# A change to a kernel

A Trainium2 kernel in raw Bass. Each change is traced through the code before it is run; then its result is given, and at the end why.

## The inputs

From the reference program:

~~~python
kernel_name = 'mk_gps_d2_gnn_r8_571f91'
~~~

The reference program's inputs, by name, type and shape:

~~~text
x: float32 [6250, 256]
src: int32 [206250]
dst: int32 [206250]
L0_gnn_Wq: float32 [256, 256]
L0_gnn_bq: float32 [256]
L0_gnn_Wk: float32 [256, 256]
L0_gnn_bk: float32 [256]
L0_gnn_Wv: float32 [256, 256]
L0_gnn_bv: float32 [256]
L0_gnn_Wo: float32 [256, 256]
L0_gnn_bo: float32 [256]
L0_mix_W_qkv: float32 [256, 768]
L0_mix_b_qkv: float32 [768]
L0_mix_W_out: float32 [256, 256]
L0_mix_b_out: float32 [256]
L0_ffn_W1: float32 [256, 1024]
L0_ffn_b1: float32 [1024]
L0_ffn_Wg: float32 [1024, 8]
L0_ffn_bg: float32 [8]
L0_ffn_Wd: float32 [8, 1024, 256]
L0_ffn_bd: float32 [8, 256]
L1_gnn_W_left: float32 [512, 256]
L1_gnn_b_left: float32 [256]
L1_gnn_W_right: float32 [256, 256]
L1_mix_Wq: float32 [256, 256]
L1_mix_bq: float32 [256]
L1_mix_Wk: float32 [256, 256]
L1_mix_bk: float32 [256]
L1_mix_Wv: float32 [256, 256]
L1_mix_bv: float32 [256]
L1_mix_Wfc: float32 [256, 256]
L1_mix_bfc: float32 [256]
L1_ffn_W_gat: float32 [256, 16]
L1_ffn_att_src: float32 [4, 4]
L1_ffn_att_dst: float32 [4, 4]
L1_ffn_b_gat: float32 [16]
L1_ffn_ln_gamma: float32 [16]
L1_ffn_ln_beta: float32 [16]
L1_ffn_W1: float32 [4, 256, 512]
L1_ffn_b1: float32 [4, 512]
L1_ffn_W2: float32 [4, 512, 256]
L1_ffn_b2: float32 [4, 256]
L1_ffn_edge_index: int32 [2, 131072]
~~~

## The kernel

This version passes the check below. Parts that the changes do not touch are left out, as marked.

~~~python
from contextlib import ExitStack
import numpy as np
import concourse.bass as bass
from concourse import mybir
ALU = mybir.AluOpType
ACT = mybir.ActivationFunctionType
F32 = mybir.dt.float32
BF16 = mybir.dt.bfloat16
I32 = mybir.dt.int32
AX = mybir.AxisListType
P = 128
N = 6250
C = 256
NT = 50
NP = NT * P
KC = C // P
LN_EPS = 1e-5
# ... lines 18 to 23 left out
def after(eng, sem, t):
    wait_reg(eng, sem, t + 1 + PRIME)
def after_dma(eng, sem, t, per=1):
    wait_reg(eng, sem, (t + 1 + PRIME) * (16 * per))
def loaded(eng, sem, t, s, per=1, slots=2):
    wait_reg(eng, sem, (t - s) * (16 * per // slots) + 16 * per)
# ... lines 30 to 34 left out
    def start(self, t):
        self.base, self.k = t * self.per, 0
# ... lines 37 to 52 left out
def two_ahead(eng, head, tail, n=NT):
    head(0, 0)
    head(1, 1)
    with eng.Fori(0, n // 2 - 1) as j:
        head(2 * j + 2, 0)
        tail(2 * j, 0)
        head(2 * j + 3, 1)
        tail(2 * j + 1, 1)
    tail(n - 2, 0)
    tail(n - 1, 1)
def ring(eng, body, n=NT, slots=2, first=0):
    with eng.Fori(first // slots, n // slots) as j:
        for s in range(slots):
            body(slots * j + s, s)
def semaphores(nc, c, before="", after=""):
# ... lines 68 to 78 left out
def rows(ap, t):
    return ap[bass.ds(t * P, P), :] if not isinstance(t, int) else ap[t * P:(t + 1) * P, :]
def row_of(ap):
    return ap.rearrange("(a n) -> a n", a=1)
def prime(sp, sems, dma_sems=()):
# ... lines 84 to 87 left out
def constants(nc, k, x):
    with ExitStack() as c:
# ... lines 90 to 97 left out
        def _(pool):
# ... lines 99 to 101 left out
            pool.memset(k.neghalf[:], -0.5).then_inc(s_set, 1)
# ... lines 103 to 117 left out
        def _(dve):
            dve.wait_ge(s_iota, 3)
            dve.tensor_scalar(k.valid[:], node[:], float(N), None, ALU.is_lt).then_inc(s_mask, 1)
# ... lines 121 to 132 left out
def layernorm_dve(dve, link, xt, xn, st, mv, ve, rstd, var_ready, rstd_ready, xn_done, t, wait_xn_free):
    link(dve.bn_stats(st[:], xt))
    link(dve.bn_aggr(mv[:], st[:]))
    dve.tensor_scalar(ve[:], mv[:, 1:2], LN_EPS, None, ALU.add).then_inc(var_ready, 1)
    wait_xn_free()
    after(dve, rstd_ready, t)
    dve.tensor_scalar(xn, xt, mv[:, 0:1], rstd[:, 0:1], ALU.subtract, ALU.mult).then_inc(xn_done, 1)
    after(dve, xn_done, t)
# ... lines 141 to 146 left out
class LaneLists:
# ... lines 148 to 150 left out
    def __init__(self, nc, k, w, c, sem):
        self.k, self.w = k, w
        sb = lambda name, shape, dt=F32: c.enter_context(nc.sbuf_tensor("l_" + name, shape, dt))
# ... lines 154 to 159 left out
        self.set_done, self.in_done, self.dve_done = sem("l_set_done"), sem("l_in_done"), sem("l_dve_step")
# ... lines 161 to 164 left out
    def load(self, sp):
        k, full, rest = self.k, self.full, self.rest
        sp.wait_ge(self.set_done, 2)
        for tile, src in ((k.srci, self.w["src"]), (k.dsti, self.w["dst"])):
            sp.dma_start(tile[0:full, :], src[0:full * LA].rearrange("(p i) -> p i", i=LA)).then_inc(self.in_done, 16)
            sp.dma_start(tile[full:P, 0:rest], row_of(src[full * LA:EA])).then_inc(self.in_done, 16)
# ... lines 171 to 176 left out
    def pad(self, pool):
        pool.memset(self.k.srci[:], 0).then_inc(self.set_done, 1)
        pool.memset(self.k.dsti[:], N).then_inc(self.set_done, 1)
# ... lines 180 to 213 left out
def project_nodes(nc, k, w):
    W3 = 6 * C
    with ExitStack() as c:
        sb = lambda name, shape, dt=F32: c.enter_context(nc.sbuf_tensor(name, shape, dt))
# ... lines 218 to 221 left out
        xt = sb("xt", [P, 2, C])
        xn = sb("xn", [P, C])
        st, mv, ve, rstd = sb("st", [P, 6]), sb("mv", [P, 2]), sb("ve", [P, 1]), sb("rstd", [P, 1])
# ... lines 225 to 249 left out
        x_in = [sem("x_in0"), sem("x_in1")]
        var_ready, rstd_ready, xn_done = sem("var_ready"), sem("rstd_ready"), sem("xn_done")
# ... lines 252 to 254 left out
        q2_done, acc_done = sem("q2_done"), sem("acc_done")
# ... lines 256 to 287 left out
        def _(sp):
# ... lines 289 to 298 left out
            def store(t, s):
                after(sp, evac_done, t)
                sp.dma_start(rows(k.Q, t), allp[:, 0:C]).then_inc(stored_q, 16)
                sp.dma_start(rows(k.KV, t), allp[:, C:3 * C]).then_inc(stored_kv, 16)
                sp.dma_start(rows(k.MV, t)[:, C:2 * C], allp[:, 5 * C:6 * C]).then_inc(stored_m, 16)
                after(sp, q2_done, t)
                sp.dma_start(rows(k.MV, t)[:, 0:C], q2[:]).then_inc(stored_m, 16)
# ... lines 306 to 311 left out
        def _(pool):
            lists.pad(pool)
            def head(t, s):
                after(pool, xn_done, t - 2)
                pool.dma_start(xt[:, s, :], rows(k.XP, t)).then_inc(x_in[s], 16)
                after(pool, var_ready, t)
                pool.tensor_tensor(rstd[:], ve[:], k.neghalf[:], ALU.pow).then_inc(rstd_ready, 1)
            def tail(t, s):
                after(pool, sq_done, t)
                pool.tensor_tensor(q4[:], q4s[:], k.half[:], ALU.pow).then_inc(q4_done, 1)
            skewed(pool, head, tail)
            pool.wait_ge(norm_sb, 1)
            pool.tensor_tensor(cr[:], cn[:], k.half[:].to_broadcast([P, KC]), ALU.pow).then_inc(root_done, 1)
        @block.vector
        def _(dve):
            ln = Chain(dve, ln_step, 2)
# ... lines 328 to 399 left out
        def _(pe):
# ... lines 401 to 414 left out
            def tail(t, s, fill):
# ... lines 416 to 423 left out
                last.then_inc(acc_done, 1)
# ... lines 425 to 436 left out
class MixOutput:
    def __init__(self, nc, k, w, c, sem):
        self.k, self.w = k, w
        sb = lambda name, shape, dt=F32: c.enter_context(nc.sbuf_tensor("a_" + name, shape, dt))
        self.wout = sb("wout", [P, KC, C])
        self.bias, self.bias2 = sb("bias", [P, C]), sb("bias2", [P, C])
        self.mvt, self.xt = sb("mvt", [P, 2 * C]), sb("xt", [P, C])
# ... lines 444 to 446 left out
        self.w_in, self.t_in, self.bias_done, self.stored = sem("a_w_in"), sem("a_t_in"), sem("a_bias_done"), sem("a_stored")
# ... lines 448 to 456 left out
    def load(self, sp, t):
        after(sp, self.ps_T, t - 1)
        after_dma(sp, self.stored, t - 1)
        sp.dma_start(self.mvt[:], rows(self.k.MV, t)).then_inc(self.t_in, 16)
        sp.dma_start(self.xt[:], rows(self.k.XP, t)).then_inc(self.t_in, 16)
    def store(self, sp, t):
        after(sp, self.out_done, t)
        sp.dma_start(rows(self.k.X1M, t), self.xt[:]).then_inc(self.stored, 16)
# ... lines 465 to 468 left out
    def dve_step(self, dve, t):
        loaded(dve, self.t_in, t, 0, per=2, slots=1)
        dve.tensor_tensor(self.xt[:], self.xt[:], self.bias[:], ALU.add).then_inc(self.xb_done, 1)
        after(dve, self.xb_done, t)
        after(dve, self.ps_O, t)
        dve.tensor_tensor(self.xt[:], self.xt[:], self.psO[:, 0:C], ALU.add).then_inc(self.out_done, 1)
# ... lines 475 to 479 left out
        loaded(pe, self.t_in, t, 0, per=2, slots=1)
# ... lines 481 to 492 left out
        sb = lambda name, shape, dt=F32: c.enter_context(nc.sbuf_tensor(name + tag, shape, dt))
# ... lines 494 to 531 left out
def edge_attention(nc, k, w):
    scale = float(DK) ** -0.5
    D1, S1 = DK + 1, BLK + 1
    with ExitStack() as c:
        sb = lambda name, shape, dt=F32: c.enter_context(nc.sbuf_tensor(name, shape, dt))
# ... lines 537 to 553 left out
        set_done, dve_step, d_done, pv_done, a_done, s_done = (sem("e_" + n) for n in (
            "set_done", "dve_step", "d_done", "pv_done", "a_done", "s_done"))
        exp_done, cx_done, o1_done, o_done, stored = (sem("e_" + n) for n in (
            "exp_done", "cx_done", "o1_done", "o_done", "stored"))
# ... lines 558 to 568 left out
        def _(sp):
# ... lines 570 to 572 left out
            def fetch(b, s):
                after(sp, pv_done, b - 2)
                sp.dma_start(idx[:, s, 0, :], src_l[:, bass.ds(b * BLK, BLK)]).then_inc(idx_in[s], 16)
                sp.dma_start(idx[:, s, 1, :], dst_l[:, bass.ds(b * BLK, BLK)]).then_inc(idx_in[s], 16)
            def store(b, s):
                after(sp, o_done, b)
                sp.dma_start(pt[:, bass.ds(b * BLK, BLK), :], O[:]).then_inc(stored, 16)
            def pair(j, tile):
                if tile:
                    mix.load(sp, j)
                for s in range(2):
                    fetch(2 * j + 2 + s, s)
                    store(2 * j + s, s)
                if tile:
                    mix.store(sp, j)
# ... lines 588 to 590 left out
            store(NBA - 2, 0)
            store(NBA - 1, 1)
            after_dma(sp, stored, NBA - 1)
            after_dma(sp, mix.stored, NT - 1)
        @block.gpsimd
        def _(pool):
            def gather(b, s):
                loaded(pool, idx_in[s], b, s, per=2)
# ... lines 599 to 604 left out
            ring(pool, gather, n=NBA)
        @block.vector
        def _(dve):
            dve.memset(bias[:], -BIG).then_inc(set_done, 1)
            dve.memset(M[:], -BIG).then_inc(set_done, 1)
            dve.memset(CX[:], 0.0).then_inc(set_done, 1)
            dve.memset(A[:], 0.0).then_inc(set_done, 1)
            dve.wait_ge(set_done, 4)
            step = Chain(dve, dve_step, 8)
            mix.dve_start(dve)
            def body(b, s):
                step.start(b)
                loaded(dve, q_in[s], b, s, per=BLK)
                loaded(dve, kv_in[s], b, s, per=BLK)
# ... lines 619 to 621 left out
                step(dve.tensor_scalar(bias1[:], k.same[:, bass.ds(b * BLK, BLK)], -1.0, BIG, ALU.add, ALU.mult))
                step(dve.tensor_copy(bias[:, :, 1:S1], bias1[:].unsqueeze(1).to_broadcast([P, HEADS, BLK])))
# ... lines 624 to 627 left out
                dve.tensor_tensor(D[:, 0], S[:, :, 1:S1], M[:, :, 1:S1], ALU.subtract)
                step(dve.tensor_tensor(D[:, 1], M[:, :, 0:BLK], M[:, :, 1:S1], ALU.subtract))
# ... lines 630 to 633 left out
                dve.tensor_tensor(PV[:, 0:DK, :, 1:S1], kv[:, s, :, C:2 * C].rearrange("p j (d h) -> p d h j", h=HEADS),
                                  E[:, 0].unsqueeze(1).to_broadcast([P, DK, HEADS, BLK]), ALU.mult).then_inc(pv_done, 1)
# ... lines 636 to 648 left out
        def _(act):
            act.wait_ge(set_done, 4)
            def body(b, s):
                after(act, d_done, b)
                act.activation(E[:], D[:], ACT.Exp, scale=scale).then_inc(exp_done, 1)
                after(act, exp_done, b)
                act.activation(CX[:, :, :, 1:S1], E[:, 1].unsqueeze(1).to_broadcast([P, D1, HEADS, BLK]), ACT.Copy)\
                    .then_inc(cx_done, 1)
                after(act, a_done, b)
                after_dma(act, stored, b - 1)
                act.activation(O[:, :, 0:D1 * HEADS], A[:, :, :, 1:S1].rearrange("p d h j -> p j (d h)"), ACT.Copy)\
                    .then_inc(o1_done, 1)
                act.activation(O[:, :, D1 * HEADS:], M[:, :, 1:S1].rearrange("p h j -> p j h"), ACT.Copy).then_inc(o_done, 1)
# ... lines 662 to 672 left out
def join_lanes(nc, k, table, length, last_node, first_node, H, D1, scale, incoming, tag):
    W = (D1 + 1) * H if H else D1
    with ExitStack() as c:
        sb = lambda name, shape, dt=F32: c.enter_context(nc.sbuf_tensor(name + tag, shape, dt))
# ... lines 677 to 684 left out
        ends_in, step, exp_done, spread, turned, joined, stored, pool_set = (sem("j_" + n) for n in (
            "ends_in", "step", "exp_done", "spread", "turned", "joined", "stored", "pool_set"))
# ... lines 687 to 704 left out
        def _(dve):
# ... lines 706 to 713 left out
            for h in range(heads):
                if H:
# ... lines 716 to 721 left out
                    dve.tensor_scalar(X[:], X[:], mx[:, 0:1], None, ALU.subtract).then_inc(x_done, 1)
# ... lines 723 to 760 left out
class GatCount:
# ... lines 762 to 765 left out
        sb = lambda name, shape, dt=F32: c.enter_context(nc.sbuf_tensor("c_" + name, shape, dt))
# ... lines 767 to 776 left out
    def load(self, sp):
        for i in range(2):
            sp.dma_start(self.nat_i[:, i, :].rearrange("i (b p) -> i b p", p=P),
                         self.w["L1_ffn_edge_index"][i].rearrange("(b i p) -> i b p", i=P, p=P)).then_inc(self.nat_in, 16)
# ... lines 781 to 788 left out
    def pe_step(self, pe, b, s):
        after(pe, self.onehots, b)
        for j in range(self.HB):
            last = pe.matmul(self.psC[:], self.oh_lo[:, s, j, :], self.oh_hi[:, s, j, :], start=False, stop=False,
                             skip_group_check=True)
# ... lines 794 to 809 left out
    def dve_step(self, dve, b, s):
        k, HB = self.k, self.HB
        after(dve, self.counted, b - 2)
        dve.tensor_tensor(self.oh_lo[:, s], k.iota[:].unsqueeze(1).to_broadcast([P, HB, P]),
                          k.lo[:, bass.ds(b * HB, HB)].unsqueeze(2).to_broadcast([P, HB, P]), ALU.is_equal)
        dve.tensor_tensor(self.oh_hi[:, s], k.iota[:, 0:HG].unsqueeze(1).to_broadcast([P, HB, HG]),
                          k.hi[:, bass.ds(b * HB, HB)].unsqueeze(2).to_broadcast([P, HB, HG]), ALU.is_equal)\
# ... lines 817 to 820 left out
def attention_output(nc, k, w):
# ... lines 822 to 824 left out
    with ExitStack() as c:
        sb = lambda name, shape, dt=F32: c.enter_context(nc.sbuf_tensor(name, shape, dt))
# ... lines 827 to 830 left out
        xm = sb("b_xm", [P, 2, C])
# ... lines 832 to 843 left out
        x_in = [sem("b_x_in0"), sem("b_x_in1")]
        r_in = [sem("b_r_in0"), sem("b_r_in1")]
        idx_done, step, d_done, e_done, att_done, ps_T, sb_T, ps_O, out_done, stored = (
            sem("b_" + n) for n in ("idx_done", "step", "d_done", "e_done", "att_done", "ps_T", "sb_T", "ps_O",
                                    "out_done", "stored"))
# ... lines 849 to 852 left out
        def _(sp):
            prime(sp, [idx_done, d_done, e_done, att_done, ps_T, sb_T, ps_O, out_done] + count.primed(),
                  [(stored, 1)])
            count.load(sp)
            sp.dma_start(wo[:], w["L0_gnn_Wo"].rearrange("(a p) n -> p a n", p=P)).then_inc(w_in, 16)
            def load(t, s):
                after(sp, out_done, t - 2)
                sp.dma_start(xm[:, s, :], rows(k.X1M, t)).then_inc(x_in[s], 16)
            def store(t, s):
                after(sp, out_done, t)
                sp.dma_start(rows(k.X1, t), xo[:]).then_inc(stored, 16)
            two_ahead(sp, load, store)
            after_dma(sp, stored, NT - 1)
        @block.gpsimd
        def _(pool):
# ... lines 868 to 873 left out
            ring(pool, gather)
        @block.vector
        def _(dve):
            ch = Chain(dve, step, 5)
            def index(t, s):
                if not isinstance(t, int) or t >= 2:
                    loaded(dve, r_in[s], t - 2, s, per=2)
                dve.tensor_copy(idx[:, s, 0:1], k.pos_i[:, bass.ds(t, 1)])
                dve.tensor_copy(idx[:, s, 1:2], k.inc_i[:, bass.ds(t, 1)]).then_inc(idx_done, 1)
            def body(t, s):
                ch.start(t)
                loaded(dve, r_in[s], t, s, per=2)
                m = r[:, s, :, D1 * HEADS:]
                ch(dve.tensor_tensor(Mx[:], m[:, 0], m[:, 1], ALU.max))
                dve.tensor_tensor(D[:], m, Mx[:].unsqueeze(1).to_broadcast([P, 2, HEADS]), ALU.subtract).then_inc(d_done, 1)
                after(dve, e_done, t)
                v = r[:, s, :, 0:D1 * HEADS].rearrange("p g (d h) -> p g d h", h=HEADS)
                for g in range(2):
                    ins = dve.tensor_tensor(T[:, g], v[:, g], E[:, g].unsqueeze(1).to_broadcast([P, D1, HEADS]), ALU.mult)
                    ch(ins)
                ch(dve.tensor_tensor(U[:], T[:, 0], T[:, 1], ALU.add))
                ch(dve.reciprocal(rz[:], U[:, DK, :]))
                after(dve, ps_T, t - 1)
                dve.tensor_tensor(att[:].rearrange("p (d h) -> p d h", h=HEADS), U[:, 0:DK],
                                  rz[:].unsqueeze(1).to_broadcast([P, DK, HEADS]), ALU.mult).then_inc(att_done, 1)
                count.dve_step(dve, t, s)
                after(dve, ps_O, t)
                loaded(dve, x_in[s], t, s)
                after_dma(dve, stored, t - 1)
                dve.tensor_tensor(xo[:], xm[:, s, :], psO[:, 0:C], ALU.add).then_inc(out_done, 1)
                ch.end()
# ... lines 905 to 922 left out
        def _(act):
            def body(t, s):
                after(act, d_done, t)
                act.activation(E[:], D[:], ACT.Exp, scale=scale).then_inc(e_done, 1)
                after(act, ps_T, t)
                after(act, ps_O, t - 1)
                act.activation(aT[:], psT[:], ACT.Copy).then_inc(sb_T, 1)
            ring(act, body)
        @block.tensor
        def _(pe):
            pe.wait_ge(w_in, 16)
            def body(t, s):
                after(pe, att_done, t)
                after(pe, sb_T, t - 1)
                for a in range(KC):
                    last = pe.transpose(psT[:, a, :], att[:, a * P:(a + 1) * P], k.ident[:])
                last.then_inc(ps_T, 1)
                after(pe, sb_T, t)
                after(pe, out_done, t - 1)
                for a in range(KC):
                    last = pe.matmul(psO[:, 0:C], aT[:, a, :], wo[:, a, :], start=(a == 0), stop=(a == KC - 1))
                last.then_inc(ps_O, 1)
                count.pe_step(pe, t, s)
            count.pe_start(pe)
            ring(pe, body)
            for b in range(NT, count.blocks):
                count.pe_step(pe, b, b % 2)
class GatSort:
# ... lines 951 to 953 left out
        sb = lambda name, shape, dt=F32: c.enter_context(nc.sbuf_tensor("o_" + name, shape, dt))
# ... lines 955 to 1015 left out
    def prepare(self, dve, b, s):
        k, rk = self.k, self.rk
        rk.start(b)
        loaded(dve, self.db_in[s], b, s)
        after(dve, self.rank_done, b - 1)
        rk(dve.tensor_copy(self.dc[:], k.dcol[:, bass.ds(b * SB, SB)]))
# ... lines 1022 to 1025 left out
        dve.tensor_tensor(self.oh_lo[:, s], k.iota[:].unsqueeze(1).to_broadcast([P, SB, P]),
                          k.lo[:, bass.ds(b * SB, SB)].unsqueeze(2).to_broadcast([P, SB, P]), ALU.is_equal)
        dve.tensor_tensor(self.oh_hi[:, s], k.iota[:, 0:HG].unsqueeze(1).to_broadcast([P, SB, HG]),
                          k.hi[:, bass.ds(b * SB, SB)].unsqueeze(2).to_broadcast([P, SB, HG]), ALU.is_equal)\
# ... lines 1030 to 1045 left out
    def dve_step(self, dve, b, s):
# ... lines 1047 to 1056 left out
        dve.tensor_copy(self.pay[:, s], k.pair[:, bass.ds(b * SB, SB), :])
# ... lines 1058 to 1060 left out
    def fetch(self, act, b, s):
        after(act, self.hots_done, b - 2)
        after(act, self.dbf_done, b - 2)
        act.dma_start(self.db[:, s, :],
                      self.w["L1_ffn_edge_index"][1, bass.ds(b * SB * P, SB * P)].partition_broadcast(P))\
            .then_inc(self.db_in[s], 16)
    def convert(self, act, b, s):
        loaded(act, self.db_in[s], b, s)
# ... lines 1069 to 1085 left out
    def pe_step(self, pe, b, s):
# ... lines 1087 to 1092 left out
        pe.matmul(self.psC, self.k.ident[:], self.C_sb[:], start=True, stop=False, skip_group_check=True)
        for j in range(SB):
            last = pe.matmul(self.psC, self.oh_lo[:, s, j, :], self.oh_hi[:, s, j, :], start=False, stop=j == SB - 1,
                             skip_group_check=True)
        last.then_inc(self.counted, 1)
GT = 5
NG = NT // GT
GW = GT * P
HALF = GW // 2
def after_step(eng, sem, g, per, i):
    wait_reg(eng, sem, g * per + i + 1 + PRIME)
def routed_ffn(nc, k, w, second, x_in_dram, x_out_dram):
# ... lines 1105 to 1108 left out
    with ExitStack() as c:
        sb = lambda name, shape, dt=F32: c.enter_context(nc.sbuf_tensor(name + tag, shape, dt))
# ... lines 1111 to 1115 left out
        xg = sb("xg", [P, 2, GT, C])
        xn = sb("xn", [P, GT, C])
        xT = sb("xT", [P, KC, GW])
        H = sb("H", [P, MH, GW])
        st, mv = sb("st", [P, GT, 6]), sb("mv", [P, GT, 2])
        ve, rstd = sb("ve", [P, GT]), sb("rstd", [P, GT])
        gate = sb("gate", [P, 2, GT, EX])
        if not second:
            wg, bg = sb("wg", [P, MH, EX]), sb("bg", [P, EX])
            L, X8, oh, cand = (sb(n, [P, GT, EX]) for n in ("L", "X8", "oh", "cand"))
            mx, sm, pr, mn = (sb(n, [P, GT]) for n in ("mx", "sm", "pr", "mn"))
# ... lines 1127 to 1129 left out
        psL = psH[:, 1, HALF:HALF + GT * EX].rearrange("p (i e) -> p i e", e=EX)
        psY = c.enter_context(nc.psum_tensor("psY" + tag, [P, 2, 2, 512], F32))
        w_in, x_in = sem("w_in"), [sem("x_in0"), sem("x_in1")]
        var_ready, rstd_ready, xn_done, ln_step = sem("var_ready"), sem("rstd_ready"), sem("xn_done"), sem("ln_step")
        tp_done, tc_done, hp_done, h_done = sem("tp_done"), sem("tc_done"), sem("hp_done"), sem("h_done")
        lg_done, lx_done, le_done, gate_done, rt_step = (sem(n) for n in ("lg_done", "lx_done", "le_done", "gate_done", "rt_step"))
        y_done, yc_done, x_done, y_step, stored = (sem(n) for n in ("y_done", "yc_done", "x_done", "y_step", "stored"))
# ... lines 1137 to 1143 left out
        TR, HS, YS = len(rounds), 2 * MH, 2 * GT
        def group(ap, g):
            return ap[bass.ds(g * GW, GW), :].rearrange("(i p) c -> p i c", p=P)
        @block.sync
        def _(sp):
            prime(sp, [var_ready, rstd_ready, xn_done, tp_done, tc_done, hp_done, h_done, lg_done, lx_done, le_done,
                       gate_done, y_done, yc_done, x_done] + (sort.primed() if sort else []), [(stored, GT)])
# ... lines 1151 to 1168 left out
            def load(g, s):
                after_dma(sp, stored, g - 2, GT)
                sp.dma_start(xg[:, s], group(x_in_dram, g)).then_inc(x_in[s], 16)
            def store(g, s):
                after(sp, x_done, g)
                for i in range(GT):
                    if second and isinstance(g, int) and (g * GT + i + 1) * P > N:
                        left = N - (g * GT + i) * P
                        if left > 0:
                            sp.dma_start(x_out_dram[N - left:N, :], xg[0:left, s, i, :]).then_inc(stored, 16)
                    else:
                        sp.dma_start(x_out_dram[bass.ds(g * GW + i * P, P), :], xg[:, s, i, :]).then_inc(stored, 16)
            skewed(sp, load, store, n=NG)
            short = (NP - N) // P if second else 0
            sp.wait_ge(stored, 16 * GT * (NG + PRIME) - 16 * short)
# ... lines 1184 to 1186 left out
        rest = range(NG * BG, GatSort.blocks) if sort else ()
        def slot(g, n):
            return g * BG + n, n % 2
        def groups(body):
            def run(eng):
                with eng.Fori(0, NG // 2 - 1) as j:
                    body(2 * j, 0, True)
                    body(2 * j + 1, 1, True)
                body(NG - 2, 0, True)
                body(NG - 1, 1, False)
            return run
        @block.gpsimd
        def _(pool):
            def power(g):
                after(pool, var_ready, g)
                pool.tensor_tensor(rstd[:], ve[:], k.neghalf[:].to_broadcast([P, GT]), ALU.pow).then_inc(rstd_ready, 1)
            def body(g, s, more):
                for n in range(BG):
                    if n == 2 + NEXT and more:
                        power(g + 1)
                    sort.pool_step(pool, *slot(g, n))
                if not sort and more:
                    power(g + 1)
            if not second:
                pool.tensor_scalar(im[:], k.iota[:, 0:EX], float(-EX), None, ALU.add).then_inc(im_done, 1)
            power(0)
# ... lines 1213 to 1220 left out
        def _(dve):
            ln = Chain(dve, ln_step, 2)
            rt = Chain(dve, rt_step, 9)
            yc = Chain(dve, y_step, GT * (2 * EX - 2))
# ... lines 1225 to 1227 left out
            def bcast(ap):
                return ap.unsqueeze(2).to_broadcast([P, GT, EX])
            def norm(g, s):
                ln.start(g)
                loaded(dve, x_in[s], g, s)
                for i in range(GT):
                    last = dve.bn_stats(st[:, i, :], xg[:, s, i, :])
                ln(last)
                for i in range(GT):
                    last = dve.bn_aggr(mv[:, i, :], st[:, i, :])
                ln(last)
                ln.end()
                dve.tensor_scalar(ve[:], mv[:, :, 1], LN_EPS, None, ALU.add).then_inc(var_ready, 1)
                after_step(dve, tp_done, g, TR, -1)
                after(dve, rstd_ready, g)
                for i in range(GT):
                    last = dve.tensor_scalar(xn[:, i, :], xg[:, s, i, :], mv[:, i, 0:1], rstd[:, i:i + 1],
                                             ALU.subtract, ALU.mult)
                last.then_inc(xn_done, 1)
                after(dve, xn_done, g)
            def route(g, s):
                if second:
                    dve.tensor_copy(gate[:, s], k.gate[:, bass.ds(g * GT, GT), :]).then_inc(gate_done, 1)
# ... lines 1251 to 1254 left out
                rt(dve.tensor_tensor(L[:], psL, bg[:].unsqueeze(1).to_broadcast([P, GT, EX]), ALU.add))
                rt(dve.tensor_reduce(mx[:], L[:], AX.X, ALU.max))
                dve.tensor_tensor(X8[:], L[:], bcast(mx[:]), ALU.subtract).then_inc(lx_done, 1)
                rt(dve.tensor_tensor(oh[:], L[:], bcast(mx[:]), ALU.is_equal))
                rt(dve.tensor_tensor(cand[:], oh[:], im[:].unsqueeze(1).to_broadcast([P, GT, EX]), ALU.mult))
                rt(dve.tensor_reduce(mn[:], cand[:], AX.X, ALU.min))
                rt(dve.tensor_tensor(oh[:], im[:].unsqueeze(1).to_broadcast([P, GT, EX]), bcast(mn[:]), ALU.is_equal))
# ... lines 1262 to 1266 left out
            def body(g, s, more):
# ... lines 1268 to 1272 left out
                for i in range(GT):
# ... lines 1274 to 1304 left out
            def body(g, s, more):
                for r, (i0, n) in enumerate(rounds):
                    after_step(act, tp_done, g, TR, r)
                    if r == 0:
                        after_step(act, hp_done, g, HS, -1)
                    act.activation(xT[:, :, i0 * P:(i0 + n) * P].rearrange("p a (i n) -> p i a n", n=P), psT[:, 0:n], ACT.Copy)\
                        .then_inc(tc_done, 1)
                for m in range(MH):
                    if sort and m in breaks:
                        sort.act_step(act, *slot(g, breaks.index(m)))
                    for h in range(2):
                        after_step(act, hp_done, g, HS, 2 * m + h)
                        act.activation(H[:, m, h * HALF:(h + 1) * HALF], psH[:, h, 0:HALF], ACT.Gelu,
                                       bias=b1[:, m:m + 1]).then_inc(h_done, 1)
                if not second:
                    after(act, lx_done, g)
                    act.activation(X8[:], X8[:], ACT.Exp).then_inc(le_done, 1)
                for n in range(2, BG):
                    sort.act_step(act, *slot(g, n))
# ... lines 1324 to 1329 left out
        def _(pe):
            pe.wait_ge(w_in, 16 * (16 if second else 20))
            def body(g, s, more):
                after(pe, xn_done, g)
                for r, (i0, n) in enumerate(rounds):
                    after_step(pe, tc_done, g, TR, r - 1)
                    for i in range(n):
                        for a in range(KC):
                            last = pe.transpose(psT[:, i, a, :], xn[:, i0 + i, a * P:(a + 1) * P], k.ident[:])
# ... lines 1339 to 1350 left out
                if not second:
                    after(pe, lx_done, g - 1)
                    for i in range(GT):
                        for m in range(MH):
                            last = pe.matmul(psL[:, i, :], H[:, m, i * P:(i + 1) * P], wg[:, m, :],
                                             start=(m == 0), stop=(m == MH - 1))
                    last.then_inc(lg_done, 1)
                for i in range(GT):
                    for h in range(2):
                        after_step(pe, yc_done, g, YS, 2 * i + h - 2)
                        for b in range(2):
                            if second:
                                e = 2 * h + b
                                for m in range(4):
                                    last = pe.matmul(psY[:, h, b, 0:C], H[:, 4 * e + m, i * P:(i + 1) * P],
                                                     w2[:, 4 * e + m, :], start=(m == 0), stop=(m == 3))
                            else:
                                e = 4 * h + 2 * b
                                for m in range(MH):
                                    last = pe.matmul(psY[:, h, b, :], H[:, m, i * P:(i + 1) * P],
                                                     w2[:, m, e:e + 2, :].rearrange("p e n -> p (e n)"),
                                                     start=(m == 0), stop=(m == MH - 1))
                        last.then_inc(y_done, 1)
                        if sort:
                            sort.pe_step(pe, *slot(g, 2 + 2 * i + h))
            if sort:
                sort.pe_start(pe)
            groups(body)(pe)
            for b in rest:
                sort.pe_step(pe, b, b % 2)
def normed_nodes(nc, k, w):
    CA = C + 1
# ... lines 1383 to 1392 stand in the diff
            "set_done", "var_ready", "rstd_ready", "xn_done", "xm_done", "acc_done", "stored", "ln_step", "fin"))
        block = c.enter_context(nc.Block())
# ... lines 1395 to 1432 stand in the diff
            dve.wait_ge(fin, 1)
        @block.tensor
        def _(pe):
            pe.wait_ge(set_done, 1)
            for a in range(3):
# ... lines 1438 to 1450 stand in the diff
        sb = lambda name, shape, dt=F32: c.enter_context(nc.sbuf_tensor("g_" + name, shape, dt))
        sem = semaphores(nc, c, before="g_")
        raw = {n: sb("raw_" + n, [P, KC, C]) for n in ("Wq", "Wk", "Wv", "Wfc")}
        T = {n: sb("T_" + n, [P, KC, C]) for n in ("Wk", "Wv", "Wfc")}
        brow = sb("brow", [1, 2, C])
        bq = sb("bq", [P, KC])
        bsum = sb("bsum", [1, 2, C])
        wl, wr = sb("wl", [P, KC, C]), sb("wr", [P, KC, C])
        GK, gkr = sb("GK", [P, KC, C]), sb("gkr", [1, C])
        PT, M2 = sb("PT", [P, KC, C]), sb("M2", [P, KC, C])
        br = sb("br", [1, C])
        wg = sb("wg", [P, KC, 16])
        att = sb("att", [P, 2, 16])
        prod = sb("prod", [P, KC, 16])
        gi, pi = sb("gi", [P, C], I32), sb("pi", [P, KC], I32)
        gf, pf = sb("gf", [P, C]), sb("pf", [P, KC])
        ps = [c.enter_context(nc.psum_tensor(f"g_ps{a}", [P, KC, C], F32)) for a in range(3)]
        psr = c.enter_context(nc.psum_tensor("g_psr", [P, 512], F32))
        w_in, iota_done, step, turned, turned_sb, mm, mm_sb = (sem(n) for n in (
            "w_in", "iota_done", "step", "turned", "turned_sb", "mm", "mm_sb"))
        block = c.enter_context(nc.Block())
        n_loads = 4 + 2 + 1 + 2 + 3 + 1 + 2
        @block.sync
        def _(sp):
            for n in raw:
                sp.dma_start(raw[n][:], w["L1_mix_" + n].rearrange("(a p) n -> p a n", p=P)).then_inc(w_in, 16)
            sp.dma_start(brow[:, 0, :], row_of(w["L1_mix_bk"])).then_inc(w_in, 16)
# ... lines 1478 to 1493 left out
        def _(dve):
# ... lines 1495 to 1505 left out
            for i in range(2):
                link(dve.tensor_tensor(prod[:], wg[:], att[:, i, :].unsqueeze(1).to_broadcast([P, KC, 16]), ALU.mult))
# ... lines 1508 to 1528 left out
        def _(pe):
# ... lines 1530 to 1537 left out
            for o in range(3):
                dst, cols = (ps[0][:, o, :], slice(o * P, (o + 1) * P)) if o < KC else (psr[0:1, 0:C], slice(C, CA))
# ... lines 1540 to 1562 left out
SLE = 4
def edge_sums(nc, k):
    with ExitStack() as c:
        sb = lambda name, shape, dt=F32: c.enter_context(nc.sbuf_tensor("s_" + name, shape, dt))
# ... lines 1567 to 1572 left out
        x_in = [sem(f"x_in{s}") for s in range(SLE)]
        stored = [sem(f"stored{s}") for s in range(SLE)]
        step, sums_done, set_done, carried = sem("step"), sem("sums_done"), sem("set_done"), sem("carried")
# ... lines 1576 to 1579 left out
        def _(sp):
# ... lines 1581 to 1584 left out
            def fetch(b, s):
                after(sp, carried, b - SLE)
                sp.dma_start(idx[:, s, :], k.srci[:, bass.ds(b * BLK, BLK)]).then_inc(idx_in[s], 16)
            ring(sp, fetch, n=NBA, slots=SLE)
        @block.scalar
        def _(act):
            def store(b, s):
                after(act, sums_done, b)
                act.dma_start(ps[:, bass.ds(b * BLK, BLK), :], x[:, s]).then_inc(stored[s], 16)
            ring(act, store, n=NBA, slots=SLE)
# ... lines 1595 to 1597 left out
        def _(pool):
            def gather(b, s, free=True):
                loaded(pool, idx_in[s], b, s, slots=SLE)
                if free:
                    wait_reg(pool, stored[s], (b - s) * (16 // SLE))
                for j in range(BLK):
                    pool.indirect_dma_start(x[:, s, j, :], None, k.XN2,
                                            bass.IndirectOffsetOnAxis(ap=idx[:, s, j:j + 1], axis=0)).then_inc(x_in[s], 16)
            for s in range(SLE):
                gather(s, s, free=False)
# ... lines 1608 to 1611 left out
        def _(dve):
            ch = Chain(dve, step, BLK)
            dve.memset(carry[:], 0.0).then_inc(set_done, 1)
            dve.wait_ge(set_done, 1)
            dve.wait_ge(lanes_in, 32)
            def body(b, s):
                ch.start(b)
                ch(dve.tensor_copy(same[:], k.same[:, bass.ds(b * BLK, BLK)]))
                loaded(dve, x_in[s], b, s, per=BLK, slots=SLE)
                prev = carry[:]
                for j in range(BLK):
                    ins = dve.scalar_tensor_tensor(out=x[:, s, j, :], in0=prev, scalar=same[:, j:j + 1], in1=x[:, s, j, :],
                                                   op0=ALU.mult, op1=ALU.add)
                    prev = x[:, s, j, :]
                    if j < BLK - 1:
                        ch(ins)
                ins.then_inc(sums_done, 1)
                after(dve, sums_done, b)
                dve.tensor_copy(carry[:], prev).then_inc(carried, 1)
                after(dve, carried, b)
                ch.end()
            ring(dve, body, n=NBA, slots=SLE)
def second_layer_nodes(nc, k, w):
    with ExitStack() as c:
        sb = lambda name, shape, dt=F32: c.enter_context(nc.sbuf_tensor("m_" + name, shape, dt))
# ... lines 1637 to 1639 left out
        xn = sb("xn", [P, 2, C])
# ... lines 1641 to 1644 left out
        st, mv, ve, rstd = sb("st", [P, 6]), sb("mv", [P, 2]), sb("ve", [P, 1]), sb("rstd", [P, 1])
# ... lines 1646 to 1649 left out
        psG = c.enter_context(nc.psum_tensor("m_psG", [P, 512], F32))
        x_in = [sem("x_in0"), sem("x_in1")]
        r_in = [sem("r_in0"), sem("r_in1")]
        names = ("idx_done", "hn_done", "xb_done", "ps_T", "sb_T", "ps_O", "x3_done", "var_ready", "rstd_ready", "xn_done",
                 "ps_U", "sb_U", "ps_G", "g_done")
        (idx_done, hn_done, xb_done, ps_T, sb_T, ps_O, x3_done, var_ready, rstd_ready, xn_done,
# ... lines 1656 to 1660 left out
        def _(sp):
            prime(sp, tiles, [(stored_x, 1), (stored_g, 1)])
            def load(t, s):
                after(sp, ps_T, t - 2)
                after(sp, xb_done, t - 2)
                sp.dma_start(xn[:, s, :], rows(k.XN2, t)).then_inc(x_in[s], 16)
                sp.dma_start(x2[:, s, :], rows(k.X2, t)).then_inc(x_in[s], 16)
            def store(t, s):
                after(sp, x3_done, t)
                sp.dma_start(rows(k.X3, t), x3[:]).then_inc(stored_x, 16)
                after(sp, g_done, t)
                sp.dma_start(rows(k.G, t), g[:]).then_inc(stored_g, 16)
            two_ahead(sp, load, store)
            after_dma(sp, stored_x, NT - 1)
            after_dma(sp, stored_g, NT - 1)
        @block.gpsimd
        def _(pool):
# ... lines 1678 to 1683 left out
            def power(t, s):
                after(pool, var_ready, t)
                pool.tensor_tensor(rstd[:], ve[:], k.neghalf[:], ALU.pow).then_inc(rstd_ready, 1)
            skewed(pool, gather, power)
        @block.vector
        def _(dve):
            ln = Chain(dve, ln_step, 2)
# ... lines 1691 to 1695 left out
            def index(t, s):
                if not isinstance(t, int) or t >= 2:
                    loaded(dve, r_in[s], t - 2, s, per=2)
                dve.tensor_copy(idx[:, s, 0:1], k.pos_i[:, bass.ds(t, 1)])
                dve.tensor_copy(idx[:, s, 1:2], k.inc_i[:, bass.ds(t, 1)]).then_inc(idx_done, 1)
            def body(t, s):
                ch.start(t)
                ln.start(t)
                loaded(dve, r_in[s], t, s, per=2)
                ch(dve.tensor_tensor(rsum[:], r[:, s, 0, :], r[:, s, 1, :], ALU.add))
                after(dve, ps_T, t - 1)
                dve.tensor_scalar(hn[:], rsum[:], rc[:, bass.ds(t, 1)], None, ALU.mult).then_inc(hn_done, 1)
                loaded(dve, x_in[s], t, s, per=2)
                dve.tensor_tensor(xb[:], x2[:, s, :], k.bias2[:], ALU.add).then_inc(xb_done, 1)
                after(dve, xb_done, t)
                after(dve, ps_O, t)
                after_dma(dve, stored_x, t - 1)
                dve.tensor_tensor(x3[:], xb[:], psO[:, 0:C], ALU.add).then_inc(x3_done, 1)
                after(dve, x3_done, t)
                layernorm_dve(dve, ln, x3[:], x3n[:], st, mv, ve, rstd, var_ready, rstd_ready, xn_done, t,
                              lambda: after(dve, ps_U, t - 1))
                after(dve, ps_G, t)
                after_dma(dve, stored_g, t - 1)
                dve.tensor_copy(g[:], psG[:, 0:24]).then_inc(g_done, 1)
                ln.end()
                ch.end()
# ... lines 1722 to 1735 left out
        def _(act):
            def body(t, s):
                after(act, ps_T, t)
                after(act, ps_O, t - 1)
                act.activation(hT[:], psT[:], ACT.Copy).then_inc(sb_T, 1)
                after(act, ps_U, t)
                after(act, ps_G, t - 1)
                act.activation(yT[:], psU[:], ACT.Copy).then_inc(sb_U, 1)
            ring(act, body)
        @block.tensor
        def _(pe):
            def body(t, s):
                loaded(pe, x_in[s], t, s, per=2)
                after(pe, sb_T, t - 1)
                for a in range(KC):
                    pe.transpose(psT[:, a, :], xn[:, s, a * P:(a + 1) * P], k.ident[:])
                after(pe, hn_done, t)
                for a in range(KC):
                    last = pe.transpose(psT[:, KC + a, :], hn[:, a * P:(a + 1) * P], k.ident[:])
                last.then_inc(ps_T, 1)
                after(pe, sb_T, t)
                after(pe, x3_done, t - 1)
                for a in range(4):
                    rhs = k.WS[:, a, :] if a < KC else k.WN[:, a - KC, :]
                    last = pe.matmul(psO[:, 0:C], hT[:, a, :], rhs, start=(a == 0), stop=(a == 3))
                last.then_inc(ps_O, 1)
                after(pe, xn_done, t)
                after(pe, sb_U, t - 1)
                for a in range(KC):
                    last = pe.transpose(psU[:, a, :], x3n[:, a * P:(a + 1) * P], k.ident[:])
                last.then_inc(ps_U, 1)
                after(pe, sb_U, t)
                after(pe, g_done, t - 1)
                for a in range(KC):
                    last = pe.matmul(psG[:, 0:24], yT[:, a, :], k.WG[:, a, :], start=(a == 0), stop=(a == KC - 1))
                last.then_inc(ps_G, 1)
            ring(pe, body)
def gat_edges(nc, k):
    GB = 16
    R = 24
    with ExitStack() as c:
        sb = lambda name, shape, dt=F32: c.enter_context(nc.sbuf_tensor("t_" + name, shape, dt))
# ... lines 1778 to 1787 left out
        sd_in, gn_in, zeroed, zero_st, placed, z_in, first_done, g0_in, moved, idx_done, step, e_done, x_done, p_done, stored = (
            sem(n) for n in ("sd_in", "gn_in", "zeroed", "zero_st", "placed", "z_in", "first_done", "g0_in", "moved",
                             "idx_done", "step", "e_done", "x_done", "p_done", "stored"))
# ... lines 1791 to 1808 left out
        def _(pool):
# ... lines 1810 to 1823 left out
            ring(pool, gather, n=nb)
        @block.vector
        def _(dve):
# ... lines 1827 to 1837 left out
            def index(b, s):
                dve.tensor_copy(idx[:, s, :], sd[:, bass.ds(b * GB, GB), 0]).then_inc(idx_done, 1)
            def move(b, s):
                loaded(dve, g_in[s], b, s, per=GB)
                dve.tensor_copy(g[:, bass.ds(b * GB, GB), :], gr[:, s]).then_inc(moved, 1)
# ... lines 1843 to 1863 left out
            link(dve.tensor_tensor(pz, e[:], M, ALU.subtract))
            link(dve.memset(e[:, :, 0:1], -BIG))
            link(dve.tensor_tensor(e[:, :, 1:LG], M[:, :, 0:LG - 1], M[:, :, 1:LG], ALU.subtract))
            dve.tensor_tensor(e[:, :, 1:LG], e[:, :, 1:LG], bias[:, 1:LG].unsqueeze(1).to_broadcast([P, HE, LG - 1]), ALU.add)\
# ... lines 1868 to 1884 left out
def gat_gates(nc, k, w):
    R = 24
    with ExitStack() as c:
        sb = lambda name, shape, dt=F32: c.enter_context(nc.sbuf_tensor("h_" + name, shape, dt))
# ... lines 1889 to 1896 left out
        mean, var, rstd = sb("mean", [P, NT]), sb("var", [P, NT]), sb("rstd", [P, NT])
# ... lines 1898 to 1908 left out
        def _(pool):
# ... lines 1910 to 1914 left out
            pool.tensor_tensor(rstd[:], var[:], k.neghalf[:].to_broadcast([P, NT]), ALU.pow).then_inc(rstd_done, 1)
# ... lines 1916 to 1922 left out
        def _(dve):
# ... lines 1924 to 1931 left out
            link(dve.tensor_tensor(D[:, 0], m[:, 0], Mx[:], ALU.subtract))
            dve.tensor_tensor(D[:, 1], m[:, 1], Mx[:], ALU.subtract).then_inc(d_done, 1)
            dve.wait_ge(d_exp, 1)
            for i in range(2):
                link(dve.tensor_tensor(T[:, i].rearrange("p t (d h) -> p t d h", h=HE),
                                       r[:, i, :, 0:20].rearrange("p t (d h) -> p t d h", h=HE),
                                       D[:, i].unsqueeze(2).to_broadcast([P, NT, 5, HE]), ALU.mult))
# ... lines 1939 to 1941 left out
            link(dve.tensor_tensor(A[:].rearrange("p t (e h) -> p t e h", h=HE),
                                   T[:, 0, :, 0:16].rearrange("p t (e h) -> p t e h", h=HE),
                                   rz[:].unsqueeze(2).to_broadcast([P, NT, HE, HE]), ALU.mult))
            def vector(i):
                return vecp[:, i, :].unsqueeze(1).to_broadcast([P, NT, 16])
            def over(ap, n):
                return ap.unsqueeze(2).to_broadcast([P, NT, n])
# ... lines 1949 to 1951 left out
            link(dve.tensor_tensor(A[:], A[:], over(mean[:], 16), ALU.subtract))
            link(dve.tensor_tensor(B[:], A[:], A[:], ALU.mult))
            link(dve.tensor_reduce(var[:], B[:], AX.X, ALU.add))
            dve.tensor_scalar(var[:], var[:], 1.0 / 16, LN_EPS, ALU.mult, ALU.add).then_inc(var_done, 1)
            dve.wait_ge(rstd_done, 1)
            link(dve.tensor_tensor(A[:], A[:], over(rstd[:], 16), ALU.mult))
# ... lines 1958 to 1961 left out
            def best(mx, oh):
                imb = im[:].unsqueeze(1).to_broadcast([P, NT, HE])
# ... lines 1964 to 1971 left out
            dve.tensor_tensor(ex[:], m2[:], m1[:], ALU.subtract).then_inc(x_done, 1)
# ... lines 1973 to 1979 left out
def program(nc, w, out, scratch):
    k = Core()
    with ExitStack() as c:
        sb = lambda name, shape, dt=F32: c.enter_context(nc.sbuf_tensor(name, shape, dt))
        k.ident, k.ones = sb("ident", [P, P]), sb("ones", [P, P])
        k.low, k.upper = sb("low", [P, P]), sb("upper", [P, P])
        k.neghalf, k.half = sb("neghalf", [P, 1]), sb("half", [P, 1])
        k.valid, k.nodef = sb("valid", [P, NT]), sb("nodef", [P, NT])
# ... lines 1988 to 1996 left out
        k.first, k.last = sb("first", [P, 1]), sb("last", [P, 1])
        k.cnt, k.start = sb("cnt", [P, NT]), sb("start", [P, NT])
        k.pos_i, k.inc_i = sb("pos_i", [P, NT], I32), sb("inc_i", [P, NT], I32)
        k.X2, k.XN2, k.X3 = scratch("X2", [NP, C]), scratch("XN2", [NP, C]), scratch("X3", [NP, C])
# ... lines 2001 to 2019 left out
        with ExitStack() as cg:
# ... lines 2021 to 2024 left out
            routed_ffn(nc, k, w, False, k.X1, k.X2)
# ... lines 2026 to 2055 left out
~~~

## The check

Each version is built for the chip and then run in the instruction-level simulator with its race detector on. The run must end, and the outputs must be finite and agree with the reference within bounds. A version can fail by a data race, a semaphore race, a deadlock, NaN or inf, wrong values, a read of memory that it has not written, or a refusal by the build. The simulator fills memory that was never written with NaN and refuses most reads of bytes that still belong to an earlier tile. The race detector takes semaphore waits and drains, with what follows from them, as order. Queue order serves between TensorE's matmuls and transposes, except in the row-tile case below; on another engine it does not order a compute instruction's write after an earlier compute instruction's read, whatever the distance. It also counts as data races, when nothing orders them, two engines on one PSUM bank and 32-partition quadrant, reads included; two matmuls from different row tiles of one tiling mode into one bank and quadrant; and two Pool instructions in which different Q7 cores both read or both write the same 16 partitions, the cores being counted from each operand's start partition. A wait on an engine's compute instruction covers its earlier compute instructions. Most reads of SBUF or PSUM bytes last written under another tensor's name are refused, padding included.

## Change 1, to the kernel above

~~~diff
--- before.py
+++ after.py
@@ -1383,10 +1383,11 @@
     with ExitStack() as c:
         sb = lambda name, shape, dt=F32: c.enter_context(nc.sbuf_tensor("n_" + name, shape, dt))
         sem = semaphores(nc, c, before="n_")
-        xt = sb("xt", [P, 2, C])
-        xn = sb("xn", [P, CA])
-        xm = sb("xm", [P, CA])
-        st, mv, ve, rstd = sb("st", [P, 6]), sb("mv", [P, 2]), sb("ve", [P, 1]), sb("rstd", [P, 1])
+        xt = sb("xt", [P, 2, GT, C])
+        xn = sb("xn", [P, 2, GT, CA])
+        xm = sb("xm", [P, 2, GT, CA])
+        st, mv = sb("st", [P, GT, 6]), sb("mv", [P, GT, 2])
+        ve, rstd = sb("ve", [P, GT]), sb("rstd", [P, GT])
         psG = [c.enter_context(nc.psum_tensor(f"n_psG{a}", [P, 512], F32)) for a in range(3)]
         x_in = [sem("x_in0"), sem("x_in1")]
         set_done, var_ready, rstd_ready, xn_done, xm_done, acc_done, stored, ln_step, fin = (sem(n) for n in (
@@ -1395,38 +1396,51 @@
         @block.sync
         def _(sp):
             prime(sp, [var_ready, rstd_ready, xn_done, xm_done, acc_done], [(stored, 1)])
-            def load(t, s):
-                after(sp, xn_done, t - 2)
-                sp.dma_start(xt[:, s, :], rows(k.X2, t)).then_inc(x_in[s], 16)
-            def store(t, s):
-                after(sp, xn_done, t)
-                sp.dma_start(rows(k.XN2, t), xn[:, 0:C]).then_inc(stored, 16)
-            two_ahead(sp, load, store)
-            after_dma(sp, stored, NT - 1)
+            def group(ap, g):
+                return ap[bass.ds(g * GW, GW), :].rearrange("(i p) c -> p i c", p=P)
+            def load(g, s):
+                after(sp, xn_done, g - 2)
+                sp.dma_start(xt[:, s], group(k.X2, g)).then_inc(x_in[s], 16)
+            def store(g, s):
+                after(sp, xn_done, g)
+                after_dma(sp, stored, g - 1)
+                sp.dma_start(group(k.XN2, g), xn[:, s, :, 0:C]).then_inc(stored, 16)
+            two_ahead(sp, load, store, n=NG)
+            after_dma(sp, stored, NG - 1)
         @block.gpsimd
         def _(pool):
-            def power(t, s):
-                after(pool, var_ready, t)
-                pool.tensor_tensor(rstd[:], ve[:], k.neghalf[:], ALU.pow).then_inc(rstd_ready, 1)
-            ring(pool, power)
+            def power(g, s):
+                after(pool, var_ready, g)
+                pool.tensor_tensor(rstd[:], ve[:], k.neghalf[:].to_broadcast([P, GT]), ALU.pow).then_inc(rstd_ready, 1)
+            ring(pool, power, n=NG)
         @block.vector
         def _(dve):
             ln = Chain(dve, ln_step, 2)
-            dve.memset(xn[:, C:CA], 1.0).then_inc(set_done, 1)
+            dve.memset(xn[:, :, :, C:CA], 1.0).then_inc(set_done, 1)
             dve.wait_ge(set_done, 1)
-            def free(t):
-                after_dma(dve, stored, t - 1)
-                after(dve, acc_done, t - 1)
-            def body(t, s):
-                ln.start(t)
-                loaded(dve, x_in[s], t, s)
-                layernorm_dve(dve, ln, xt[:, s, :], xn[:, 0:C], st, mv, ve, rstd, var_ready, rstd_ready, xn_done, t,
-                              lambda: free(t))
+            def body(g, s):
+                ln.start(g)
+                loaded(dve, x_in[s], g, s)
+                for i in range(GT):
+                    last = dve.bn_stats(st[:, i, :], xt[:, s, i, :])
+                ln(last)
+                for i in range(GT):
+                    last = dve.bn_aggr(mv[:, i, :], st[:, i, :])
+                ln(last)
                 ln.end()
-                dve.tensor_scalar(xm[:], xn[:], k.valid[:, bass.ds(t, 1)], None, ALU.mult).then_inc(xm_done, 1)
-                after(dve, xm_done, t)
-            ring(dve, body)
-            after(dve, acc_done, NT - 1)
+                dve.tensor_scalar(ve[:], mv[:, :, 1], LN_EPS, None, ALU.add).then_inc(var_ready, 1)
+                after_dma(dve, stored, g - 2)
+                after(dve, acc_done, g - 2)
+                after(dve, rstd_ready, g)
+                for i in range(GT):
+                    last = dve.tensor_scalar(xn[:, s, i, 0:C], xt[:, s, i, :], mv[:, i, 0:1], rstd[:, i:i + 1],
+                                             ALU.subtract, ALU.mult)
+                last.then_inc(xn_done, 1)
+                after(dve, xn_done, g)
+                dve.tensor_tensor(xm[:, s], xn[:, s], k.valid[:, bass.ds(g * GT, GT)].unsqueeze(2).to_broadcast([P, GT, CA]),
+                                  ALU.mult).then_inc(xm_done, 1)
+            ring(dve, body, n=NG)
+            after(dve, acc_done, NG - 1)
             dve.tensor_copy(k.gram[:, 0, :], psG[0][:, 0:CA])
             dve.tensor_copy(k.gram[:, 1, :], psG[1][:, 0:CA])
             dve.tensor_copy(k.gramr[:], psG[2][0:1, 0:CA]).then_inc(fin, 1)
@@ -1438,13 +1452,16 @@
                 pe.matmul(psG[a][:, 0:P], k.zero1[:], k.ones[0:1, :], start=True, stop=True)
                 pe.matmul(psG[a][:, P:2 * P], k.zero1[:], k.ones[0:1, :], start=True, stop=True)
                 pe.matmul(psG[a][:, 2 * P:3 * P], k.zero1[:], k.ones[0:1, :], start=True, stop=True)
-            def body(t, s):
-                after(pe, xm_done, t)
-                for a in range(KC):
-                    pe.matmul(psG[a][:, 0:CA], xm[:, a * P:(a + 1) * P], xn[:], start=False, stop=False, skip_group_check=True)
-                pe.matmul(psG[2][0:1, 0:CA], xm[:, C:CA], xn[:], start=False, stop=False, skip_group_check=True)\
-                    .then_inc(acc_done, 1)
-            ring(pe, body)
+            def body(g, s):
+                after(pe, xm_done, g)
+                for i in range(GT):
+                    for a in range(KC):
+                        pe.matmul(psG[a][:, 0:CA], xm[:, s, i, a * P:(a + 1) * P], xn[:, s, i, :], start=False, stop=False,
+                                  skip_group_check=True)
+                    last = pe.matmul(psG[2][0:1, 0:CA], xm[:, s, i, C:CA], xn[:, s, i, :], start=False, stop=False,
+                                     skip_group_check=True)
+                last.then_inc(acc_done, 1)
+            ring(pe, body, n=NG)
 def fold_second_layer(nc, k, w):
     CA = C + 1
     with ExitStack() as c:
~~~

### Trace

1. The hunks in order.
- Buffers: `xt` becomes [P,2,5,256], `xn` and `xm` [P,2,5,257], `st` [P,5,6], `mv` [P,5,2], `ve` and `rstd` [P,5].
- SP: `load` and `store` move whole groups of 640 rows, with `n=NG`. `store` gains `after_dma(sp, stored, g - 1)`.
- Pool: `power` works on [P,5] with `neghalf` broadcast.
- DVE: the ones column is memset in both slots. `layernorm_dve` is replaced by five-fold loops. The waits on `stored` and `acc_done` go from t-1 to g-2. The mask becomes one `tensor_tensor` with `k.valid` broadcast, and `after(dve, xm_done, t)` is removed.
- PE: five sets of three matmuls per group, with one `acc_done` increment.

2. Loop counts. `NG = NT // GT` is 50 // 5 = 10, and `GW` is 640. `ring` with n=10 runs j = 0..4 with s = 0, 1, so g = 0..9. `two_ahead` does heads 0 and 1, then j = 0..3 gives heads 2..9 and tails 0..7, then tails 8 and 9. Every group is loaded and stored once. The names are module-level, so they are defined before the call.

3. Rows and shapes. `group` takes rows g*640 to g*640+639 and maps row i*128+p to [p, i]. Group 9 ends at 6400 = NP. The load writes `xt[:, s]`, [128,5,256]. The store reads `xn[:, s, :, 0:C]`, [128,5,256] with a row step of 257, into the same-shaped DRAM view. Partitions come from dim 0 on the SBUF side, and the last dim is contiguous. Were all NP rows of `X2` written? In the first `routed_ffn`, `short` is 0 and every i takes the full-tile store, so yes.

4. Load semaphores. `loaded(dve, x_in[s], g, s)` waits (g-s)*8+16: 16 for g=0, 32 for g=2, 80 for g=8. Each load adds 16. Can load g+2 mix with load g on one semaphore? It waits on `xn_done` g, which DVE raises only after its `loaded` wait for g. That wait also covers the `bn_stats` and normalisation reads of `xt[:, s]`, because `xn_done` sits on the last of the five and covers the earlier ones. No overlap.

5. The statistics chain on DVE. Five `bn_stats` write separate rows of `st`, then `ln(last)`; five `bn_aggr` read them, then `ln(last)` again. Two links per group match `Chain(dve, ln_step, 2)`, and `norm` in `routed_ffn` has the same sequence. The Trainium skill's VectorE page warns that same-engine read-after-write needs a semaphore, and the links are there for that. `mv` and `st` are rewritten in g+1 only after `after(dve, xn_done, g)`, which covers all their readers.

6. `ve` and `rstd`. Pool's `power(g)` waits `var_ready` g. DVE rewrites `ve` in g+1 after having waited `rstd_ready` g, so Pool's read is over. Pool rewrites `rstd` for g+1 after `var_ready` g+1, which DVE issues after its wait on `xn_done` g, so the DVE reads of `rstd` are over. `neghalf` is [P,1] broadcast to [P,5] with all SBUF operands, which is legal for Pool.

7. The store semaphore. Does waiting for `stored` g-2 allow two stores in flight to fill each other's count? The warning about two DMAs sharing one semaphore applies here. `store(g)` first waits `after_dma(sp, stored, g - 1)`, so store g is issued only after store g-1 has fully landed. One store is in flight at a time. For g=2 DVE waits (1+PRIME)*16, met by the priming and store 0; store 1 cannot add before that value stands. For g=0 SP waits PRIME*16, the primed amount, and the DVE value is 16 lower. This closes with the added line.

8. Reuse of `xn[:, s]`. In g DVE writes the slot of g-2. Its readers were store g-2 (`after_dma(dve, stored, g - 2)`), the PE matmuls of g-2 (`after(dve, acc_done, g - 2)`), and DVE's own mask multiply of g-2. Queue order does not order this write after that read, and the explicit wait on `xm_done` is gone. PE starts group g-2 only after `xm_done` of g-2, so `acc_done` g-2 implies that the multiply has ended. Closed transitively. With g=2, `acc_done` must reach 1+PRIME, which is group 0.

9. `xm[:, s]`. Write g follows the PE reads of g-2 through the same `acc_done` wait, and so also the earlier write. Could `xm_done` increments for g and g+1 arrive out of order, now that DVE does not wait between? Body g+1 waits on its `ln` links and on `xn_done` g+1, carried by later DVE instructions, and such a wait covers the earlier multiply. PE's count is therefore unambiguous. The multiply reads `xn[:, s]` after `after(dve, xn_done, g)`.

10. The ones column. `dve.memset(xn[:, :, :, C:CA], 1.0)` covers 10 columns across both slots, and DVE waits `set_done` 1. Later writes touch 0:C only, so the multiply and the matmuls read all 257 columns written under the name `xn`. `xm` is wholly written as [P,5,257] before PE reads it.

11. The mask. `k.valid[:, bass.ds(g * GT, GT)]` gives columns 5g..5g+4 of 50; g=9 ends at 49. Column 5g+i covers node (5g+i)*128+p, the same row that slot i holds. The broadcast to [P,5,257] has the same form as the `k.lo` broadcast elsewhere. Multiplying by the value equals the old per-partition scalar.

12. PE. Each matmul has 257 fp32 columns in one 2 KiB bank. `start=False` continues on banks set up by the unchanged zeroing matmuls. That zeroing leaves columns either with a clear bit (overwritten) or with a set bit on zero (added), and each tile then accumulates in the same order 0..49 as before. The third matmul writes partition 0 of `psG[2]`. `acc_done` on the last of 15 covers all, as matmuls complete in order. DVE reads the banks only after `after(dve, acc_done, NG - 1)`.

13. Deadlock. SP order is load 0, load 1, load 2, store 0, load 3, store 1, and so on. Load 2 needs `xn_done` 0, which needs load 0 and primed counts. DVE body 2 needs store 0 and `acc_done` 0; store 0 needs only `xn_done` 0. Load 3 needs `xn_done` 1, and body 1 needs nothing later than load 1. A middle trip, g=5, needs store 3 and `acc_done` 3; store 3 follows load 5, which needs `xn_done` 3. The tail needs stores 8 and 9, with `xn_done` 8 and 9. No cycle.

14. Space. `xt` takes 10240 bytes, `xn` and `xm` 10280 each; growth is about 27 KB per partition in a phase that held about 4 KB. The persistent total is in left-out lines and cannot be formed. `routed_ffn` already holds `xg`, `xn`, `xT`, `H` and weights, a larger set.

15. Weighing. The riskiest new access is the rewrite of an `xn`/`xm` slot after the removal of the `xm_done` wait; `after(dve, acc_done, g - 2)` and `after_dma(dve, stored, g - 2)` close it, with the serialised stores keeping the count exact. No fault was found; the remaining doubt is unseen space. The forecast is a pass.

Verdict before the run: it passes the check (chance of passing: 90 in 100).

### Result

The version passed the check.

## Why change 1 passed

A near version failed with a semaphore race:

~~~text
SemaphoreRace: DVE (I-13677) waits for semaphore $108 n_stored >= 112, which can be met by SP (I-13581) (incremented it to 112) and also by SP (I-13605) (incremented it to 128): on hardware the wait may pass after either.
~~~

From that version to this one:

~~~diff
--- before.py
+++ after.py
@@ -1404,4 +1404,5 @@
             def store(g, s):
                 after(sp, xn_done, g)
+                after_dma(sp, stored, g - 1)
                 sp.dma_start(group(k.XN2, g), xn[:, s, :, 0:C]).then_inc(stored, 16)
             two_ahead(sp, load, store, n=NG)
~~~

The easiest break is the count on `stored`. With one `xn`, `free(t)` made DVE wait for `stored` t-1 before writing `xn` and raising `xn_done` t, so store t was issued only after store t-1 had landed.

The change gives `xn` two slots, and DVE waits only for `after_dma(dve, stored, g - 2)`. Store g-1 needs just `xn_done` g-1, so it can be in flight beside store g-2 on the same semaphore. The added `after_dma(sp, stored, g - 1)` in `store` puts the order back: store g is issued only after the full count of store g-1.

The near version lacks that one line. Its message has DVE waiting for `n_stored >= 112`, which SP's increment to 112 or the one to 128 can meet. DVE's only wait on `stored` is the g-2 wait in `body`, so the two increments are those of stores g-2 and g-1.

The deciding rule is in the Trainium skill's DMA page: when two DMAs in flight share a semaphore, early completions of the later fill the count of the earlier. The message applies the same rule. On a chip, `xn[:, s]` could then be rewritten while its store still reads it (not run).

The removed `xm_done` wait is covered by `after(dve, acc_done, g - 2)`, since PE begins a group only after its `xm_done`.

The trace in hindsight. The forecast was right. Step 7 decided it: it asked whether two stores could fill each other's count and closed that with the added `after_dma(sp, stored, g - 1)`, the very line whose absence gives the race.

The recount agrees: ten groups, load waits of 16, 32 and 80, and 10240 + 10280 + 10280 = 30800 bytes against 4104 before.

Step 7's "the primed amount" rests on the left-out body of `prime`, step 5's links on the left-out `Chain`, and step 14 on a total that cannot be formed. The pass settles that the build finds space and that the priming serves these waits in the simulator.

To carry over. When a buffer gets a second slot and the consumer's wait on a DMA semaphore moves from the last transfer to the one before it, check that transfers sharing that semaphore are still issued one after the other's full count or after the wait that must not count them, or have a semaphore per slot.
